# A change to a kernel

A Trainium2 kernel in Tile. Each change is traced through the code before it is run; then its result is given, and at the end why.

## The kernel

This version passes the check below. Parts that the changes do not touch are left out, as marked.

~~~python
import math
from contextlib import ExitStack
import concourse.bass as bass
import concourse.tile as tile
from concourse import mybir
from concourse._compat import with_exitstack
from concourse.masks import make_identity
FP = mybir.dt.float32
AF = mybir.ActivationFunctionType
ALU = mybir.AluOpType
AX = mybir.AxisListType
PSUM = bass.MemoryType.PSUM
P = 128
D = 512
NC = D // P
XH, XHD = 16, 32
IMG = 257
CHUNK = 512
# ... lines 19 to 21 left out
GH = 2
NG = SH // GH
GW = GH * SHD
# ... lines 25 to 30 left out
def general_block(ctx: ExitStack, tc: tile.TileContext, a: dict, out: bass.AP):
# ... lines 32 to 34 left out
    small = ctx.enter_context(tc.tile_pool(name="small", bufs=3))
    aw = ctx.enter_context(tc.tile_pool(name="aw", bufs=2))
    ps_a = ctx.enter_context(tc.tile_pool(name="ps_a", bufs=3, space=PSUM))
    ps_o = ctx.enter_context(tc.tile_pool(name="ps_o", bufs=1, space=PSUM))
    def bank(name, shape=(P, 512)):
        return ps_a.tile(list(shape), FP, tag="a", name=name)
# ... lines 41 to 48 left out
    def inv_sqrt(dst, src):
        m, n = src.shape
        nc.gpsimd.tensor_tensor(dst, src, neghalf[:m, :n], op=ALU.pow)
# ... lines 52 to 68 left out
        for nm in "qkv":
# ... lines 70 to 80 left out
    with ExitStack() as xs:
        ps_s = xs.enter_context(tc.tile_pool(name="ps_x", bufs=1, space=PSUM))
        wp = xs.enter_context(tc.tile_pool(name="xw", bufs=4))
        xc = xs.enter_context(tc.tile_pool(name="xc", bufs=1))
        rowp = xs.enter_context(tc.tile_pool(name="rowp", bufs=2))
        blk = xs.enter_context(tc.tile_pool(name="blk", bufs=2))
        krp = xs.enter_context(tc.tile_pool(name="krp", bufs=3))
        wide = xs.enter_context(tc.tile_pool(name="wide", bufs=3))
        vp_ = xs.enter_context(tc.tile_pool(name="vp_", bufs=5))
        spill = xs.enter_context(tc.tile_pool(name="spill", bufs=1, space=bass.MemoryType.DRAM))
        def load_w(nm):
            t = wp.tile([P, NC, D], FP, tag="w", name=f"w_{nm}")
            nc.sync.dma_start(out=t, in_=a[nm])
            return t
# ... lines 95 to 107 left out
        blocks, tiles = [], []
        m = -(-IMG // 3)
        blocks.append(("img", 0, IMG, [(o, min(m, IMG - o)) for o in range(0, IMG, m)]))
        for l0 in range(IMG, n_ctx, CHUNK):
            n = min(CHUNK, n_ctx - l0)
            blocks.append(("txt", l0, n, [(o, min(P, n - o)) for o in range(0, n, P)]))
        for b, (part, _, _, ts) in enumerate(blocks):
            for j, (o, m) in enumerate(ts):
                tiles.append((b, part, o, m))
        NB, NT = len(blocks), len(tiles)
        firsts = {"img": 0, "txt": len(blocks[0][3])}
        lasts = {"img": firsts["txt"] - 1, "txt": NT - 1}
        widest = {"img": blocks[0][3][0][1], "txt": P}
        tile0 = [0]
        for blk_ in blocks:
            tile0.append(tile0[-1] + len(blk_[3]))
        def row_groups(ts):
            got = []
# ... lines 126 to 131 left out
        ctx_sb, kraw, kdram = {}, {}, {}
        def load_ctx(b, again=""):
            _, l0, n, _ = blocks[b]
            t = blk.tile([P, NC, CHUNK], FP, tag="ctx", name=f"ctx{again}_{b}")
            nc.sync.dma_start(
                out=t[:, :, :n],
                in_=a["ctxT"][:, l0 : l0 + n].rearrange("(c p) l -> p c l", p=P),
            )
            ctx_sb[b] = t
        kw, vw, kb, vb = {}, {}, {}, {}
        qw = load_w("q_w")
# ... lines 143 to 163 left out
        nc.scalar.activation(qsq, q, AF.Square, accum_out=qss)
# ... lines 165 to 168 left out
        qn = xc.tile([P, D], FP, tag="qn", name="qn")
        nc.vector.scalar_tensor_tensor(qn, q, qr, nqw, ALU.mult, ALU.mult)
        qT = {}
        for part in ("img", "txt"):
# ... lines 173 to 179 left out
        sq = {}
        rinv = xc.tile([P, NT], FP, tag="rinv", name="rinv")
        def keys(b, o):
            part, _, n, _ = blocks[b]
            if o == 0:
                kraw[b] = krp.tile([P, NC, CHUNK], FP, tag="kraw", name=f"kraw_{b}")
                sq[b] = wide.tile([P, NC, CHUNK], FP, tag="wide", name=f"sq_{b}")
            kp = bank(f"kp_{b}_{o}")
            for c in range(NC):
                nc.tensor.matmul(
                    kp[:, :n],
                    lhsT=kw[part][:, c, o * P : (o + 1) * P],
                    rhs=ctx_sb[b][:, c, :n],
                    start=(c == 0),
                    stop=(c == NC - 1),
                )
            bias = kb[part][:, o : o + 1]
            nc.scalar.activation(kraw[b][:, o, :n], kp[:, :n], AF.Identity, bias=bias)
            nc.scalar.activation(sq[b][:, o, :n], kp[:, :n], AF.Square, bias=bias)
            if o == NC - 1:
                for w in (2, 1):
                    nc.gpsimd.tensor_tensor(
                        sq[b][:, :w, :n], sq[b][:, :w, :n], sq[b][:, w : 2 * w, :n], op=ALU.add
                    )
                kdram[b] = spill.tile([P, NC, n], FP, tag=f"kd_{b}", name=f"kd_{b}")
                nc.sync.dma_start(out=kdram[b], in_=kraw[b][:, :, :n])
        def key_norms(b):
            ts = blocks[b][3]
            sp = bank(f"ssq_{b}")
            for j, (o, m) in enumerate(ts):
                nc.tensor.matmul(
                    sp[:m, j : j + 1],
                    lhsT=sq[b][:, 0, o : o + m],
                    rhs=ones[:, 0:1],
                    start=True,
                    stop=True,
                )
            ms = small.tile([P, 4], FP, tag="ms", name=f"ms_{b}")
            for j0, j1, m in row_groups(ts):
                nc.vector.tensor_scalar(
                    ms[:m, j0:j1], sp[:m, j0:j1], 1.0 / D, 1e-6, ALU.mult, ALU.add
                )
                inv_sqrt(rinv[:m, tile0[b] + j0 : tile0[b] + j1], ms[:m, j0:j1])
        def scores(t, which):
            b, part, o, m = tiles[t]
            s = ps_s.tile([P, 4, CHUNK], FP, tag="s", name=f"s{which}_{t}")
            for g in range(NC):
                for i in range(4):
                    rows = slice(i * XHD, (i + 1) * XHD)
                    nc.tensor.matmul(
                        s[:m, i, g * P : (g + 1) * P],
                        lhsT=kraw[b][rows, g, o : o + m],
                        rhs=qT[part][rows, g, :],
                        start=True,
                        stop=True,
                    )
            return s
        mx, m_bc = {}, {}
        def largest(t):
            b, part, o, m = tiles[t]
            s = scores(t, "a")
            if t == firsts[part]:
                mx[part] = xc.tile([P, 4, CHUNK], FP, tag=f"mx_{part}", name=f"mx_{part}")
                nc.vector.tensor_scalar(mx[part][:m], s[:m], rinv[:m, t : t + 1], None, ALU.mult)
            else:
                nc.vector.scalar_tensor_tensor(
                    mx[part][:m], s[:m], rinv[:m, t : t + 1], mx[part][:m], ALU.mult, ALU.max
                )
        def query_max(part):
# ... lines 249 to 255 left out
            qm = small.tile([P, XH], FP, tag="qm", name=f"qm_{part}")
            nc.vector.tensor_reduce(qm, tp[:, :, :w], AX.X, ALU.max)
            dg = wide.tile([P, XH, P], FP, tag="wide", name=f"dg_{part}")
# ... lines 259 to 264 left out
            bp = ps_s.tile([P, 4, CHUNK], FP, tag="s", name=f"mb_{part}")
# ... lines 266 to 273 left out
            m_bc[part] = xc.tile([P, 4, CHUNK], FP, tag=f"mb_{part}", name=f"mb_{part}")
            nc.scalar.copy(m_bc[part], bp)
        vv = {}
        def values(t):
            b, part, o, m = tiles[t]
            vv[t] = vp_.tile([P, D], FP, tag="v", name=f"v_{t}")
            vp = bank(f"vp_{t}")
            for c in range(NC):
                nc.tensor.matmul(
                    vp[:m, :],
                    lhsT=ctx_sb[b][:, c, o : o + m],
                    rhs=vw[part][:, c, :],
                    start=(c == 0),
                    stop=(c == NC - 1),
                )
            nc.scalar.copy(vv[t][:m, :], vp[:m, :])
        LAG = 6
        slots = [(b, o) for b in range(NB) for o in range(NC)]
# ... lines 292 to 321 left out
        def load_keys(b):
            n = blocks[b][2]
            kraw[b] = krp.tile([P, NC, CHUNK], FP, tag="kraw", name=f"kback_{b}")
            nc.sync.dma_start(out=kraw[b][:, :, :n], in_=kdram[b])
        lsum, avp = {}, {}
        def weights(t):
            b, part, o, m = tiles[t]
            s = scores(t, "b")
            p = wide.tile([P, 4, CHUNK], FP, tag="wide", name=f"p_{t}")
            nc.vector.scalar_tensor_tensor(
                p[:m], s[:m], rinv[:m, t : t + 1], m_bc[part][:m], ALU.mult, ALU.subtract
            )
            nc.scalar.activation(p[:m], p[:m], AF.Exp)
            if t == firsts[part]:
                lsum[part] = xc.tile([P, 4, CHUNK], FP, tag=f"mx_{part}", name=f"l_{part}")
                nc.gpsimd.tensor_copy(lsum[part][:m], p[:m])
            else:
                nc.gpsimd.tensor_tensor(lsum[part][:m], lsum[part][:m], p[:m], op=ALU.add)
            return p
        def weigh(t, p):
            b, part, o, m = tiles[t]
            if t == firsts[part]:
                avp[part] = ps_o.tile([P, NC, P], FP, tag="o", name=f"av_{part}")
            for g in range(NC):
                for i in range(4):
                    hd = 4 * g + i
                    nc.tensor.matmul(
                        avp[part][i * XHD : (i + 1) * XHD, g, :],
                        lhsT=vv[t][:m, hd * XHD : (hd + 1) * XHD],
                        rhs=p[:m, i, g * P : (g + 1) * P],
                        start=(t == firsts[part] and g == 0),
                        stop=(t == lasts[part] and g == NC - 1),
                        skip_group_check=True,
                    )
        attT = {}
        def finish(part):
            w = widest[part]
            lp = bank(f"lsum_{part}")
# ... lines 360 to 382 left out
        ow = load_w("o_w")
# ... lines 384 to 404 left out
        nc.vector.tensor_tensor(att, attT["txt"], attT["img"], ALU.add)
# ... lines 406 to 410 left out
    ps_s = ctx.enter_context(tc.tile_pool(name="ps_s", bufs=2, space=PSUM))
# ... lines 412 to 442 left out
    for nm in ("shared_gate", "shared_up", "shared_down"):
# ... lines 444 to 455 left out
    def project(g):
        w = groups.pop(g)
        for nm in "qkv":
# ... lines 459 to 461 left out
        got = []
        for nm in "qk":
# ... lines 464 to 474 left out
            for k in range(GH):
                hd = g * GH + k
# ... lines 477 to 484 left out
            got.append(t)
        vp = bank(f"svp_{g}", (P, GW))
        for c in range(NC):
            nc.tensor.matmul(
                vp, lhsT=hT2[:, c, :], rhs=w["v"][0][:, c, :], start=(c == 0), stop=(c == NC - 1)
            )
        v = sa2.tile([P, GW], FP, tag="sv", name=f"sv_{g}")
        nc.vector.tensor_tensor(v, vp, bv[:, g * GW : (g + 1) * GW], ALU.add)
        return (*got, v)
    def attend(g, qt, kt, v):
# ... lines 495 to 497 left out
        nm = small.tile([P, GH], FP, tag="snm", name=f"snm_{g}")
        nc.vector.tensor_reduce(nm, s, AX.X, ALU.max, negate=True)
        p = sa2.tile([P, GH, P], FP, tag="sp", name=f"sp_{g}")
        l = small.tile([P, GH], FP, tag="sl", name=f"sl_{g}")
        for k in range(GH):
            nc.scalar.activation(
                p[:, k, :], s[:, k, :], AF.Exp, bias=nm[:, k : k + 1], accum_out=l[:, k : k + 1]
            )
        rl = small.tile([P, GH], FP, tag="srl", name=f"srl_{g}")
        nc.vector.reciprocal(rl, l)
        tp = bank(f"spt_{g}", (P, GH, P))
# ... lines 509 to 511 left out
        nc.scalar.copy(pt, tp)
        o = bank(f"so_{g}", (P, GH, SHD))
# ... lines 514 to 518 left out
        for k in range(GH):
            hd = g * GH + k
            nc.vector.tensor_scalar(
                ao[:, :, hd * nb : (hd + 1) * nb, :].rearrange("s j b i -> s b j i"),
# ... lines 523 to 528 left out
    for g in range(NG):
        got = project(g)
# ... lines 531 to 540 left out
        if pending is not None:
            attend(*pending)
        pending = (g, *got)
# ... lines 544 to 561 left out
    before = sa.tile([P, E, E], FP, tag="before", name="before")
# ... lines 563 to 572 left out
    def top(t, n, k, name):
# ... lines 574 to 581 left out
        rank = small.tile([P, n], FP, tag=f"rank{n}", name=f"rank_{name}")
        nc.vector.tensor_reduce(rank, gt, AX.X, ALU.add)
        sel = small.tile([P, n], FP, tag=f"sel{n}", name=f"sel_{name}")
        nc.vector.tensor_scalar(sel, rank, float(k), None, ALU.is_lt)
        return sel
    lp = bank("gate_ps")
    for c in range(NC):
        nc.tensor.matmul(
            lp[:, :E], lhsT=hT3[:, c, :], rhs=gw[:, c, :], start=(c == 0), stop=(c == NC - 1)
        )
    prob = sa.tile([P, E], FP, tag="prob", name="prob")
    nc.scalar.activation(prob, lp[:, :E], AF.Sigmoid)
# ... lines 594 to 611 left out
    wsum = small.tile([P, 1], FP, tag="wsum", name="wsum")
    nc.vector.tensor_reduce(wsum, gate, AX.X, ALU.add)
    nc.vector.tensor_scalar(wsum, wsum, 1e-20, None, ALU.add)
    winv = small.tile([P, 1], FP, tag="winv", name="winv")
# ... lines 616 to 618 left out
    sp = ps_s.tile([P, 2, D], FP, tag="s", name="shared_ps")
    for k, nm in enumerate(("shared_gate", "shared_up")):
        for c in range(NC):
            nc.tensor.matmul(
                sp[:, k, :], lhsT=hT3[:, c, :], rhs=shared[nm][:, c, :], start=(c == 0), stop=(c == NC - 1)
            )
    ssig = sa.tile([P, D], FP, tag="ssig", name="ssig")
    nc.scalar.activation(ssig, sp[:, 0, :], AF.Sigmoid)
    nc.vector.tensor_tensor(ssig, ssig, sp[:, 0, :], ALU.mult)
    nc.vector.tensor_tensor(ssig, ssig, sp[:, 1, :], ALU.mult)
    sT = sa.tile([P, NC, P], FP, tag="sT", name="sT")
    def expert_up(e):
        w13, _ = experts[e]
# ... lines 632 to 642 left out
    def expert_down(e, hg):
        _, w2 = experts.pop(e)
        tp = bank(f"hgt_{e}", (P, 2, P))
# ... lines 646 to 648 left out
        nc.scalar.copy(ht, tp)
# ... lines 650 to 665 left out
    expert_down(*pending)
    res = sa.tile([P, D], FP, tag="res", name="res")
    nc.vector.tensor_tensor(res, acc, x2, ALU.add)
    nc.sync.dma_start(out=out, in_=res)
@with_exitstack
def fast_block(ctx: ExitStack, tc: tile.TileContext, a: dict, out: bass.AP, amiss: bass.AP):
    nc = tc.nc
# ... lines 673 to 679 stand in the diff
        return ps_a.tile(list(shape), FP, tag="a", name=name)
    x0 = const.tile([P, D], FP, tag="x0", name="x0")
    nc.sync.dma_start(out=x0, in_=a["x"])
    ident = const.tile([P, P], FP, tag="ident", name="ident")
    make_identity(nc, ident)
    ones = const.tile([P, P], FP, tag="ones", name="ones")
    nc.gpsimd.memset(ones, 1.0)
    neghalf = const.tile([P, 4], FP, tag="neghalf", name="neghalf")
    nc.gpsimd.memset(neghalf, -0.5)
    def inv_sqrt(dst, src):
        m, n = src.shape
        nc.gpsimd.tensor_tensor(dst, src, neghalf[:m, :n], op=ALU.pow)
    def layernorm(dst, src, name):
        st = small.tile([P, 6], FP, tag="ln_st", name=f"st_{name}")
        nc.vector.bn_stats(st, src)
        mv = small.tile([P, 2], FP, tag="ln_mv", name=f"mv_{name}")
        nc.vector.bn_aggr(mv, st)
        ve = small.tile([P, 1], FP, tag="ln_ve", name=f"ve_{name}")
        nc.vector.tensor_scalar(ve, mv[:, 1:2], 1e-5, None, ALU.add)
        rs = small.tile([P, 1], FP, tag="ln_rs", name=f"rs_{name}")
        inv_sqrt(rs, ve)
        return nc.vector.tensor_scalar(dst, src, mv[:, 0:1], rs, ALU.subtract, ALU.mult)
    def transpose4(dst, src, name):
        t = bank(f"tp_{name}", (P, NC, P))
        for c in range(NC):
            nc.tensor.transpose(t[:, c, :], src[:, c * P : (c + 1) * P], ident)
        nc.vector.tensor_copy(dst, t)
    def load_group(g):
        w = {}
        for nm in "qkv":
            t = aw.tile([P, 4, GW], FP, tag=f"w{nm}", name=f"w{nm}_{g}")
            nc.sync.dma_start(out=t, in_=a[f"w{nm}_codes"][g])
            s = aw.tile([P, GW], FP, tag=f"s{nm}", name=f"s{nm}_{g}")
# ... lines 713 to 715 left out
            )
            w[nm] = (t, s)
        return w
    groups = {}
    x1 = const.tile([P, D], FP, tag="x1", name="x1")
    x0ob = const.tile([P, D], FP, tag="x0ob", name="x0ob")
# ... lines 722 to 737 stand in the diff
            t = xc.tile([P, NC], FP, tag=f"col_{nm}", name=f"col_{nm}")
            src = a[nm]
            if len(src.shape) == 1:
                with nc.allow_non_contiguous_dma(reason="a column per chunk of 128 channels"):
                    nc.sync.dma_start(out=t, in_=src.rearrange("(c p) -> p c", p=P))
            else:
                nc.sync.dma_start(out=t, in_=src)
            return t
        blocks, tiles = [], []
        m = -(-IMG // 3)
        blocks.append(("img", 0, IMG, [(o, min(m, IMG - o)) for o in range(0, IMG, m)]))
        for l0 in range(IMG, n_ctx, CHUNK):
            n = min(CHUNK, n_ctx - l0)
            blocks.append(("txt", l0, n, [(o, min(P, n - o)) for o in range(0, n, P)]))
        for b, (part, _, _, ts) in enumerate(blocks):
            for o, m in ts:
                tiles.append((b, part, o, m))
        NB, NT = len(blocks), len(tiles)
        firsts = {"img": 0, "txt": len(blocks[0][3])}
        lasts = {"img": firsts["txt"] - 1, "txt": NT - 1}
        widest = {"img": blocks[0][3][0][1], "txt": P}
        tile0 = [0]
        for blk_ in blocks:
            tile0.append(tile0[-1] + len(blk_[3]))
        def row_groups(ts):
            got = []
            for j, (_, m) in enumerate(ts):
                if got and got[-1][2] == m:
                    got[-1][1] = j + 1
                else:
# ... lines 768 to 826 stand in the diff
                    lhsT=sq[b][:, 0, o : o + m],
                    rhs=ones[:, 0:1],
# ... lines 829 to 840 stand in the diff
            s = ps_s.tile([P, 4, CHUNK], FP, tag="s", name=f"s{which}_{t}")
            for g in range(NC):
                for i in range(4):
                    rows = slice(i * XHD, (i + 1) * XHD)
                    nc.tensor.matmul(
                        s[:m, i, g * P : (g + 1) * P],
                        lhsT=kraw[b][rows, g, o : o + m],
                        rhs=qT[part][rows, g, :],
                        start=True,
                        stop=True,
                    )
            return s
        mx, m_bc, qm = {}, {}, {}
        def largest(t, s):
# ... lines 855 to 861 stand in the diff
            else:
                nc.vector.scalar_tensor_tensor(
                    mx[part][:m], s[:m], rinv[:m, t : t + 1], mx[part][:m], ALU.mult, ALU.max
                )
        def query_max(part, name):
            w = widest[part]
            tp = ps_s.tile([P, XH, P], FP, tag="s", name=f"mt_{name}")
            flat = mx[part].rearrange("p i c -> p (i c)")
            for hd in range(XH):
                nc.tensor.transpose(
                    tp[:, hd, :w], flat[:w, hd * P : (hd + 1) * P], ident[:w, :w]
                )
# ... lines 874 to 882 stand in the diff
                bp = bank(f"mbp_{name}_{i}")
                nc.tensor.matmul(
                    bp,
                    lhsT=ones,
                    rhs=dg[:, 4 * i : 4 * i + 4, :].rearrange("p h q -> p (h q)"),
# ... lines 888 to 921 stand in the diff
            nc.scalar.activation(p[:m], p[:m], AF.Exp)
            return p, s
        def weigh(t, p, first, last):
            b, part, o, m = tiles[t]
            for g in range(NC):
                for i in range(4):
# ... lines 928 to 934 stand in the diff
                        skip_group_check=True,
                    )
        def add_up(lp, p, m, first, last):
            for i in range(4):
                nc.tensor.matmul(
                    lp[i * XHD : (i + 1) * XHD, :],
                    lhsT=ones[:m, :XHD],
                    rhs=p[:m, i, :],
                    start=first,
                    stop=last,
# ... lines 945 to 951 stand in the diff
        transpose4(hT, h, "hx")
        qp = bank("q_ps")
        for c in range(NC):
            nc.tensor.matmul(qp, lhsT=hT[:, c, :], rhs=qw[:, c, :], start=(c == 0), stop=(c == NC - 1))
        q = rowp.tile([P, D], FP, tag="h", name="q")
        nc.vector.tensor_tensor(q, qp, qb, ALU.add)
        qsq = rowp.tile([P, D], FP, tag="h", name="qsq")
        qss = small.tile([P, 1], FP, tag="qss", name="qss")
        nc.scalar.activation(qsq, q, AF.Square, accum_out=qss)
        qms = small.tile([P, 1], FP, tag="qms", name="qms")
# ... lines 962 to 970 stand in the diff
                qk, qn, 1.0 / math.sqrt(XHD), nk[part], ALU.mult, ALU.mult
# ... lines 972 to 1013 stand in the diff
        nc.vector.tensor_tensor(
            att_img.rearrange("p g q -> p (g q)"),
            avp["img"].rearrange("p g q -> p (g q)"),
            rl,
            ALU.mult,
        )
        vbs = small.tile([P, NC], FP, tag="vbs", name="vbs")
        nc.gpsimd.tensor_tensor(vbs, vb["img"], vb["txt"], op=ALU.add)
# ... lines 1022 to 1035 stand in the diff
        UP_TO_DATE = (2, 6)
        lsum = xc.tile([P, 4, CHUNK], FP, tag="ls", name="ls")
        def into_sums(t, p, first):
            m = tiles[t][3]
            if first:
                nc.gpsimd.tensor_copy(lsum[:m], p[:m])
            else:
                nc.gpsimd.tensor_tensor(lsum[:m], lsum[:m], p[:m], op=ALU.add)
        def open_epoch(name):
            avp["txt"] = ps_o.tile([P, NC, P], FP, tag="o", name=f"av_{name}")
            if "av" in kept:
                nc.tensor.matmul(
                    avp["txt"].rearrange("p g q -> p (g q)"),
                    lhsT=ident,
                    rhs=kept["av"],
                    start=True,
                    stop=False,
                    skip_group_check=True,
                )
        def add_kept(lp):
            if "l" in kept:
                nc.tensor.matmul(
                    lp, lhsT=ident, rhs=kept["l"], start=True, stop=False, skip_group_check=True
# ... lines 1059 to 1083 stand in the diff
                pend = None
# ... lines 1085 to 1114 stand in the diff
                groups[1] = load_group(1)
        k, p = pend
        lpt = bank("lpt")
        first = add_kept(lpt)
        add_up(lpt, lsum, P, first, False)
        add_up(lpt, p, tiles[k][3], False, True)
        weigh(k, p, False, True)
        rl = rowp.tile([P, D], FP, tag="h", name="rl_txt")
        att = xc.tile([P, NC, P], FP, tag="hT", name="attT")
        op = bank("o_ps")
        for c in range(NC):
            cs = slice(c * P, (c + 1) * P)
            nc.vector.reciprocal(rl[:, cs], lpt[:, cs])
            nc.vector.tensor_tensor(att[:, c, :], avp["txt"][:, c, :], rl[:, cs], ALU.mult)
            nc.vector.tensor_tensor(att[:, c, :], att[:, c, :], att_img[:, c, :], ALU.add)
            nc.tensor.matmul(op, lhsT=att[:, c, :], rhs=ow[:, c, :], start=(c == 0), stop=(c == NC - 1))
        nc.vector.tensor_tensor(x1, op, x0ob, ALU.add)
        q_new = query_max("txt", "end")
        ex = small.tile([P, XH], FP, tag="ex", name="ex_end")
        nc.vector.tensor_tensor(ex, q_new, qm["txt"], ALU.subtract)
        nc.vector.tensor_tensor(over, over, ex, ALU.max)
    ps_s = ctx.enter_context(tc.tile_pool(name="ps_s", bufs=2, space=PSUM))
    sa = ctx.enter_context(tc.tile_pool(name="sa", bufs=1))
    sa2 = ctx.enter_context(tc.tile_pool(name="sa2", bufs=2))
    ew = ctx.enter_context(tc.tile_pool(name="ew", bufs=WBUFS))
    ffp = ctx.enter_context(tc.tile_pool(name="ffp", bufs=2))
# ... lines 1141 to 1167 left out
    for nm in ("shared_gate", "shared_up", "shared_down"):
# ... lines 1169 to 1180 left out
    def project(g):
        w = groups.pop(g)
        for nm in "qkv":
# ... lines 1184 to 1186 left out
        got = []
        for nm in "qk":
            pp = bank(f"{nm}p_{g}", (P, GH, P))
# ... lines 1190 to 1199 left out
            for k in range(GH):
                hd = g * GH + k
                if nm == "q":
                    nc.vector.tensor_scalar(
                        t[:, k, :], pp[:, k, :], bq[:, hd : hd + 1], qscale, ALU.add, ALU.mult
                    )
                else:
                    nc.scalar.activation(
                        t[:, k, :], pp[:, k, :], AF.Identity, bias=bk[:, hd : hd + 1]
                    )
            got.append(t)
        vp = bank(f"svp_{g}", (P, GW))
        for c in range(NC):
            nc.tensor.matmul(
                vp, lhsT=hT2[:, c, :], rhs=w["v"][0][:, c, :], start=(c == 0), stop=(c == NC - 1)
            )
        v = sa2.tile([P, GW], FP, tag="sv", name=f"sv_{g}")
        nc.vector.tensor_tensor(v, vp, bv[:, g * GW : (g + 1) * GW], ALU.add)
        return (*got, v)
    def attend(g, qt, kt, v):
# ... lines 1220 to 1222 left out
        nm = small.tile([P, GH], FP, tag="snm", name=f"snm_{g}")
        nc.vector.tensor_reduce(nm, s, AX.X, ALU.max, negate=True)
        p = sa2.tile([P, GH, P], FP, tag="sp", name=f"sp_{g}")
        l = small.tile([P, GH], FP, tag="sl", name=f"sl_{g}")
        for k in range(GH):
            nc.scalar.activation(
                p[:, k, :], s[:, k, :], AF.Exp, bias=nm[:, k : k + 1], accum_out=l[:, k : k + 1]
            )
        rl = small.tile([P, GH], FP, tag="srl", name=f"srl_{g}")
        nc.vector.reciprocal(rl, l)
        tp = bank(f"spt_{g}", (P, GH, P))
# ... lines 1234 to 1236 left out
        nc.scalar.copy(pt, tp)
        o = bank(f"so_{g}", (P, GH, SHD))
# ... lines 1239 to 1243 left out
        for k in range(GH):
            hd = g * GH + k
            nc.vector.tensor_scalar(
                ao[:, :, hd * nb : (hd + 1) * nb, :].rearrange("s j b i -> s b j i"),
# ... lines 1248 to 1253 left out
    for g in range(NG):
        got = project(g)
# ... lines 1256 to 1265 left out
        if pending is not None:
            attend(*pending)
        pending = (g, *got)
# ... lines 1269 to 1282 left out
    top_over = small.tile([P, 1], FP, tag="top_over", name="top_over")
    nc.vector.tensor_reduce(top_over, over, AX.X, ALU.max)
    far = small.tile([P, 1], FP, tag="far", name="far")
    nc.vector.tensor_scalar(far, top_over, FAR, None, ALU.is_gt)
    n_far = bank("n_far")
# ... lines 1288 to 1293 left out
    before = sa.tile([P, E, E], FP, tag="before", name="before")
# ... lines 1295 to 1318 left out
    lp = bank("gate_ps")
# ... lines 1320 to 1350 left out
    sp = ps_s.tile([P, 2, D], FP, tag="s", name="shared_ps")
    for k, nm in enumerate(("shared_gate", "shared_up")):
# ... lines 1353 to 1361 left out
    def expert_up(e):
        w13, _ = experts[e]
# ... lines 1364 to 1374 left out
    def expert_down(e, hg):
        _, w2 = experts.pop(e)
# ... lines 1377 to 1401 left out
def tile_block(tc: tile.TileContext, a: dict, out: bass.AP):
    nc = tc.nc
    with tc.tile_pool(name="guard", bufs=1) as gp:
# ... lines 1405 to 1421 left out
    for nm in ("q_w", "k_w", "v_w", "k_img_w", "v_img_w", "o_w"):
        a[nm] = _rows(i[x_ + nm].T)
    for nm in ("q_b", "v_b", "v_img_b", "o_b", "norm_q_w", "norm_k_w", "norm_k_img_w"):
        a[nm] = i[x_ + nm]
    for nm in ("k_b", "k_img_b"):
        a[nm] = i[x_ + nm].reshape(NC, P).T
    for nm in "qkv":
# ... lines 1429 to 1433 left out
    for nm in ("bq", "bk"):
        a[nm] = i[s_ + nm].reshape(SH, SHD).T
    for nm in ("bv", "bo"):
# ... lines 1437 to 1443 left out
    for nm in ("shared_gate", "shared_up", "shared_down"):
# ... lines 1445 to 1463 left out
~~~

## The check

Each version is built for the chip and then run in the instruction-level simulator with its race detector on. The run must end, and the outputs must be finite and agree with the reference within bounds. A version can fail by a data race, a semaphore race, a deadlock, NaN or inf, wrong values, a read of memory that it has not written, or a refusal by the build. The simulator fills memory that was never written with NaN and refuses most reads of bytes that still belong to an earlier tile. Tile gives a tile its slot at its first write; tiles of one tag take their slots in the order in which the code first writes them, while other ready work may be reordered; a deadlock over slots is found when the kernel is built. The race detector takes semaphore waits and drains, with what follows from them, as order. Queue order serves between TensorE's matmuls and transposes, except in the row-tile case below; on another engine it does not order a compute instruction's write after an earlier compute instruction's read, whatever the distance. It also counts as data races, when nothing orders them, two engines on one PSUM bank and 32-partition quadrant, reads included; two matmuls from different row tiles of one tiling mode into one bank and quadrant; and two Pool instructions in which different Q7 cores both read or both write the same 16 partitions, the cores being counted from each operand's start partition. A wait on an engine's compute instruction covers its earlier compute instructions. Most reads of SBUF or PSUM bytes last written under another tensor's name are refused, padding included.

## Change 1, to the kernel above

~~~diff
--- before.py
+++ after.py
@@ -673,7 +673,6 @@
     n_ctx = a["ctxT"].shape[1]
     const = ctx.enter_context(tc.tile_pool(name="const", bufs=1))
     small = ctx.enter_context(tc.tile_pool(name="small", bufs=3))
-    aw = ctx.enter_context(tc.tile_pool(name="aw", bufs=2))
     ps_a = ctx.enter_context(tc.tile_pool(name="ps_a", bufs=3, space=PSUM))
     ps_o = ctx.enter_context(tc.tile_pool(name="ps_o", bufs=1, space=PSUM))
     def bank(name, shape=(P, 512)):
@@ -722,16 +721,14 @@
     over = const.tile([P, XH], FP, tag="over", name="over")
     with ExitStack() as xs:
         ps_s = xs.enter_context(tc.tile_pool(name="ps_x", bufs=1, space=PSUM))
-        wp = xs.enter_context(tc.tile_pool(name="xw", bufs=4))
         xc = xs.enter_context(tc.tile_pool(name="xc", bufs=1))
         rowp = xs.enter_context(tc.tile_pool(name="rowp", bufs=2))
-        blk = xs.enter_context(tc.tile_pool(name="blk", bufs=3))
-        krp = xs.enter_context(tc.tile_pool(name="krp", bufs=2))
-        wide = xs.enter_context(tc.tile_pool(name="wide", bufs=4))
-        mbp = xs.enter_context(tc.tile_pool(name="mbp", bufs=2))
-        vp_ = xs.enter_context(tc.tile_pool(name="vp_", bufs=5))
-        def load_w(nm):
-            t = wp.tile([P, NC, D], FP, tag="w", name=f"w_{nm}")
+        two = xs.enter_context(tc.tile_pool(name="two", bufs=2))
+        early = ExitStack()
+        ep = early.enter_context(tc.tile_pool(name="early", bufs=3, side="right"))
+        def early_tile(name):
+            return ep.tile([P, NC, D], FP, tag="e", name=name)
+        def load_w(nm, t):
             nc.sync.dma_start(out=t, in_=a[nm])
             return t
         def load_cols(nm):
@@ -768,59 +765,64 @@
                     got.append([j, j + 1, m])
             return got
         ctx_sb, kraw = {}, {}
+        HALF = CHUNK // 2
         def load_ctx(b):
-            _, l0, n, _ = blocks[b]
-            t = blk.tile([P, NC, CHUNK], FP, tag="ctx", name=f"ctx_{b}")
+            part, l0, n, _ = blocks[b]
+            t = two.tile([P, NC, CHUNK], FP, tag="ctx", name=f"ctx_{b}")
+            if part == "txt" and n < CHUNK:
+                nc.vector.memset(t[:, :, n:], 0.0)
             nc.sync.dma_start(
                 out=t[:, :, :n],
                 in_=a["ctxT"][:, l0 : l0 + n].rearrange("(c p) l -> p c l", p=P),
             )
             ctx_sb[b] = t
         kw, vw, kb, vb = {}, {}, {}, {}
-        kw["img"] = load_w("k_img_w")
+        kw["img"] = load_w("k_img_w", early_tile("w_k_img_w"))
         load_ctx(0)
         kb["img"] = load_cols("k_img_b")
-        qw = load_w("q_w")
-        rows4 = wide.tile([P, 4, CHUNK], FP, tag="wide", name="rows4")
+        qw = load_w("q_w", early_tile("w_q_w"))
+        rows4 = xc.tile([P, 4, CHUNK], FP, tag="ls", name="rows4")
         for k, nm in enumerate(("q_b", "norm_q_w", "norm_k_img_w", "norm_k_w")):
             nc.sync.dma_start(out=rows4[:, k, :], in_=a[nm].partition_broadcast(P))
         qb, nqw = rows4[:, 0, :], rows4[:, 1, :]
         nk = {"img": rows4[:, 2, :], "txt": rows4[:, 3, :]}
-        kw["txt"] = load_w("k_w")
+        vw["img"] = load_w("v_img_w", early_tile("w_v_img_w"))
+        kw["txt"] = load_w("k_w", xc.tile([P, NC, D], FP, tag="kw", name="w_k_w"))
         kb["txt"] = load_cols("k_b")
         load_ctx(1)
-        vw["txt"] = load_w("v_w")
+        vw["txt"] = load_w("v_w", xc.tile([P, NC, D], FP, tag="vw", name="w_v_w"))
         vb["img"] = load_cols("v_img_b")
         vb["txt"] = load_cols("v_b")
         nc.sync.dma_start(out=x0ob, in_=a["o_b"].partition_broadcast(P))
         nc.gpsimd.tensor_tensor(x0ob, x0ob, x0, op=ALU.add)
+        ow = load_w("o_w", xc.tile([P, NC, D], FP, tag="ow", name="w_o_w"))
         sq = {}
         rinv = xc.tile([P, NT], FP, tag="rinv", name="rinv")
-        def keys(b, o):
-            part, _, n, _ = blocks[b]
+        def img_keys(o):
+            n = blocks[0][2]
             if o == 0:
-                kraw[b] = krp.tile([P, NC, CHUNK], FP, tag="kraw", name=f"kraw_{b}")
-                sq[b] = wide.tile([P, NC, CHUNK], FP, tag="wide", name=f"sq_{b}")
-            kp = bank(f"kp_{b}_{o}")
+                kraw[0] = two.tile([P, NC, CHUNK], FP, tag="kraw", name="kraw_0")
+                sq[0] = xc.tile([P, NC, CHUNK], FP, tag="sq", name="sq_0")
+            kp = bank(f"kp_{o}")
             for c in range(NC):
                 nc.tensor.matmul(
                     kp[:, :n],
-                    lhsT=kw[part][:, c, o * P : (o + 1) * P],
-                    rhs=ctx_sb[b][:, c, :n],
+                    lhsT=kw["img"][:, c, o * P : (o + 1) * P],
+                    rhs=ctx_sb[0][:, c, :n],
                     start=(c == 0),
                     stop=(c == NC - 1),
                 )
-            bias = kb[part][:, o : o + 1]
-            nc.scalar.activation(kraw[b][:, o, :n], kp[:, :n], AF.Identity, bias=bias)
-            nc.scalar.activation(sq[b][:, o, :n], kp[:, :n], AF.Square, bias=bias)
+            bias = kb["img"][:, o : o + 1]
+            nc.scalar.activation(kraw[0][:, o, :n], kp[:, :n], AF.Identity, bias=bias)
+            nc.scalar.activation(sq[0][:, o, :n], kp[:, :n], AF.Square, bias=bias)
             if o == NC - 1:
                 for w in (2, 1):
                     nc.gpsimd.tensor_tensor(
-                        sq[b][:, :w, :n], sq[b][:, :w, :n], sq[b][:, w : 2 * w, :n], op=ALU.add
+                        sq[0][:, :w, :n], sq[0][:, :w, :n], sq[0][:, w : 2 * w, :n], op=ALU.add
                     )
-        def key_norms(b):
-            ts = blocks[b][3]
-            sp = bank(f"ssq_{b}")
+        def key_norms(b, js):
+            ts = [blocks[b][3][j] for j in js]
+            sp = bank(f"ssq_{b}_{js[0]}")
             for j, (o, m) in enumerate(ts):
                 nc.tensor.matmul(
                     sp[:m, j : j + 1],
@@ -829,12 +831,116 @@
                     start=True,
                     stop=True,
                 )
-            ms = small.tile([P, 4], FP, tag="ms", name=f"ms_{b}")
+            ms = small.tile([P, 4], FP, tag="ms", name=f"ms_{b}_{js[0]}")
+            t0 = tile0[b] + js[0]
             for j0, j1, m in row_groups(ts):
                 nc.vector.tensor_scalar(
                     ms[:m, j0:j1], sp[:m, j0:j1], 1.0 / D, 1e-6, ALU.mult, ALU.add
                 )
-                inv_sqrt(rinv[:m, tile0[b] + j0 : tile0[b] + j1], ms[:m, j0:j1])
+                inv_sqrt(rinv[:m, t0 + j0 : t0 + j1], ms[:m, j0:j1])
+        def quarters(w):
+            return {
+                (0, 0): w[:, 0:2, :HALF],
+                (0, 1): w[:, 0:2, HALF:],
+                (1, 0): w[:, 2:4, :HALF],
+                (1, 1): w[:, 2:4, HALF:],
+            }
+        right = {}
+        def weight_sums(kind, w):
+            q = quarters(w)
+            t = xc.tile([P, 3, 2, HALF], FP, tag=f"{kind}t", name=f"{kind}t")
+            t2, t3, t4 = (t[:, k, :, :] for k in range(3))
+            nc.vector.tensor_tensor(t3, q[1, 1], q[0, 1], ALU.subtract)
+            nc.vector.tensor_tensor(q[0, 1], q[0, 1], q[0, 0], ALU.subtract)
+            nc.vector.tensor_tensor(t2, q[1, 1], q[0, 1], ALU.subtract)
+            nc.vector.tensor_tensor(t4, q[1, 0], t2, ALU.subtract)
+            right[kind] = {1: q[0, 0], 2: q[1, 0], 3: q[1, 1], 4: t4, 5: q[0, 1], 6: t2, 7: t3}
+        left = {}
+        def ctx_sums(b):
+            q = quarters(ctx_sb[b])
+            t = xc.tile([P, 4, 2, HALF], FP, tag="xsum", name=f"xs_{b}")
+            s1, s2, s3, s4 = (t[:, k, :, :] for k in range(4))
+            sub = ALU.subtract
+            nc.gpsimd.tensor_tensor(s1, q[0, 1], q[1, 1], op=ALU.add)
+            nc.gpsimd.tensor_tensor(s2, s1, q[0, 0], op=sub)
+            nc.gpsimd.tensor_tensor(s4, q[1, 0], s2, op=sub)
+            nc.gpsimd.tensor_tensor(s3, q[0, 0], q[0, 1], op=sub)
+            left[b] = {1: q[0, 0], 2: q[1, 0], 3: s4, 4: q[1, 1], 5: s1, 6: s2, 7: s3}
+        vv, part_of, banks = {}, {}, {}
+        def product(kind, b, k, first):
+            x, w = left[b][k], right[kind][k]
+            if first:
+                banks[kind] = bank(f"{kind}p{k}_{b}", (P, 2, HALF))
+            t = banks[kind]
+            for h in range(2):
+                hs = slice(h * P, (h + 1) * P)
+                for c in range(2):
+                    lhs, rhs = (w[:, c, hs], x[:, c, :]) if kind == "k" else (x[:, c, hs], w[:, c, :])
+                    nc.tensor.matmul(
+                        t[:, h, :],
+                        lhsT=lhs,
+                        rhs=rhs,
+                        start=(first and h == 0 and c == 0),
+                        stop=(h == 1 and c == 1),
+                        skip_group_check=True,
+                    )
+            return t
+        def piece(kind, nm):
+            t = part_of[kind, nm] = xc.tile([P, 2, HALF], FP, tag=f"{kind}{nm}", name=f"{kind}{nm}")
+            return t
+        def finish_quarter(kind, b, i, j, t, more):
+            if kind == "v":
+                dst = vv[b][:, 2 * i : 2 * i + 2, j * HALF : (j + 1) * HALF]
+                if more is None:
+                    nc.scalar.copy(dst, t)
+                else:
+                    nc.vector.tensor_tensor(dst, t, more, ALU.add)
+                return
+            for h in range(2):
+                o = 2 * j + h
+                dst = kraw[b][:, o, i * HALF : (i + 1) * HALF]
+                bias = kb["txt"][:, o : o + 1]
+                if more is None:
+                    nc.scalar.activation(dst, t[:, h, :], AF.Identity, bias=bias)
+                else:
+                    nc.vector.scalar_tensor_tensor(
+                        dst, t[:, h, :], bias, more[:, h, :], ALU.add, ALU.add
+                    )
+        def squares(b, i):
+            ks = slice(i * HALF, (i + 1) * HALF)
+            if i == 0:
+                sq[b] = xc.tile([P, NC, CHUNK], FP, tag="sq", name=f"sq_{b}")
+            nc.scalar.activation(sq[b][:, :, ks], kraw[b][:, :, ks], AF.Square)
+            for w in (2, 1):
+                nc.gpsimd.tensor_tensor(
+                    sq[b][:, :w, ks], sq[b][:, :w, ks], sq[b][:, w : 2 * w, ks], op=ALU.add
+                )
+        def step(b, k):
+            for kind in "kv":
+                if k == 1:
+                    if kind == "k":
+                        kraw[b] = two.tile([P, NC, CHUNK], FP, tag="kraw", name=f"kraw_{b}")
+                    else:
+                        vv[b] = two.tile([P, NC, D], FP, tag="v", name=f"v_{b}")
+                    nc.scalar.copy(piece(kind, "p1"), product(kind, b, 1, True))
+                elif k == 2:
+                    finish_quarter(kind, b, 0, 0, product(kind, b, 2, False), None)
+                elif k == 6:
+                    t = product(kind, b, 6, True)
+                    nc.vector.tensor_tensor(piece(kind, "z"), t, part_of[kind, "p1"], ALU.add)
+                elif k == 5:
+                    t = product(kind, b, 5, True)
+                    nc.vector.tensor_tensor(piece(kind, "w"), t, part_of[kind, "z"], ALU.add)
+                elif k == 3:
+                    finish_quarter(kind, b, 0, 1, product(kind, b, 3, False), part_of[kind, "z"])
+                elif k == 7:
+                    finish_quarter(kind, b, 1, 1, product(kind, b, 7, True), part_of[kind, "w"])
+                elif k == 4:
+                    finish_quarter(kind, b, 1, 0, product(kind, b, 4, False), part_of[kind, "z"])
+            if k == 3:
+                squares(b, 0)
+            if k == 4:
+                squares(b, 1)
         qT = {}
         def scores(t, which):
             b, part, o, m = tiles[t]
@@ -855,7 +961,7 @@
             b, part, o, m = tiles[t]
             if t == firsts[part]:
                 if part == "img":
-                    mx[part] = wide.tile([P, 4, CHUNK], FP, tag="wide", name="mx_img")
+                    mx[part] = early_tile("mx_img")
                 else:
                     mx[part] = xc.tile([P, 4, CHUNK], FP, tag="mx", name="mx_txt")
                 nc.vector.tensor_scalar(mx[part][:m], s[:m], rinv[:m, t : t + 1], None, ALU.mult)
@@ -874,9 +980,8 @@
             q_m = xc.tile([P, XH], FP, tag=f"qm_{name}", name=f"qm_{name}")
             nc.vector.tensor_reduce(q_m, tp[:, :, :w], AX.X, ALU.max)
             return q_m
-        def on_all(q_m, name):
-            dg = wide.tile([P, XH, P], FP, tag="wide", name=f"dg_{name}")
-            t = mbp.tile([P, 4, CHUNK], FP, tag="mb", name=f"mb_{name}")
+        def on_all(q_m, dst, name, d=None):
+            dg = two.tile([P, XH, P], FP, tag="p", name=f"dg_{name}")
             for i in range(4):
                 for hd in range(4 * i, 4 * i + 4):
                     nc.vector.tensor_scalar(dg[:, hd, :], ident, q_m[:, hd : hd + 1], None, ALU.mult)
@@ -888,34 +993,34 @@
                     start=True,
                     stop=True,
                 )
-                nc.scalar.copy(t[:, i, :], bp)
-            return t
-        vv = {}
-        def values(t):
-            b, part, o, m = tiles[t]
-            if part == "txt":
-                vv[t] = vp_.tile([P, D], FP, tag="v", name=f"v_{t}")
-            elif t == firsts[part]:
-                vimg = wide.tile([P, 4, CHUNK], FP, tag="wide", name="v_img")
-                for k in range(len(blocks[b][3])):
-                    vv[t + k] = vimg[:, k, :]
+                if d is not None:
+                    r = slice(i * XHD, (i + 1) * XHD)
+                    nc.vector.scalar_tensor_tensor(
+                        d[r, :], bp[r, :], -1.0, dst[r, i, :], ALU.mult, ALU.add
+                    )
+                nc.scalar.copy(dst[:, i, :], bp)
+            if d is not None:
+                nc.scalar.activation(d, d, AF.Exp)
+        def img_values(t):
+            _, _, o, m = tiles[t]
+            if t == 0:
+                vv[0] = early_tile("v_img")
             vp = bank(f"vp_{t}")
             for c in range(NC):
                 nc.tensor.matmul(
                     vp[:m, :],
-                    lhsT=ctx_sb[b][:, c, o : o + m],
-                    rhs=vw[part][:, c, :],
+                    lhsT=ctx_sb[0][:, c, o : o + m],
+                    rhs=vw["img"][:, c, :],
                     start=(c == 0),
                     stop=(c == NC - 1),
                 )
-            nc.scalar.copy(vv[t][:m, :], vp[:m, :])
+            nc.scalar.copy(vv[0][:m, t, :], vp[:m, :])
         lsum, avp = {}, {}
-        fresh = {"l": True, "av": True}
         kept = {}
         def weights(t):
             b, part, o, m = tiles[t]
             s = scores(t, "b")
-            p = wide.tile([P, 4, CHUNK], FP, tag="wide", name=f"p_{t}")
+            p = two.tile([P, 4, CHUNK], FP, tag="p", name=f"p_{t}")
             nc.vector.scalar_tensor_tensor(
                 p[:m], s[:m], rinv[:m, t : t + 1], m_bc[part][:m], ALU.mult, ALU.subtract
             )
@@ -928,7 +1033,7 @@
                     hd = 4 * g + i
                     nc.tensor.matmul(
                         avp[part][i * XHD : (i + 1) * XHD, g, :],
-                        lhsT=vv[t][:m, hd * XHD : (hd + 1) * XHD],
+                        lhsT=vv[b][:m, t - tile0[b], hd * XHD : (hd + 1) * XHD],
                         rhs=p[:m, i, g * P : (g + 1) * P],
                         start=(first and g == 0),
                         stop=(last and g == NC - 1),
@@ -945,7 +1050,7 @@
                     skip_group_check=True,
                 )
         for o in range(NC):
-            keys(0, o)
+            img_keys(o)
         h = rowp.tile([P, D], FP, tag="h", name="h_x")
         layernorm(h, x0, "x")
         hT = xc.tile([P, NC, P], FP, tag="hT", name="hT_x")
@@ -962,9 +1067,10 @@
         nc.vector.tensor_scalar(qms, qss, 1.0 / D, 1e-6, ALU.mult, ALU.add)
         qr = small.tile([P, 1], FP, tag="qr", name="qr")
         inv_sqrt(qr, qms)
-        qn = xc.tile([P, D], FP, tag="qn", name="qn")
+        qn = xc.tile([P, D], FP, tag="kept_l", name="qn")
         nc.vector.scalar_tensor_tensor(qn, q, qr, nqw, ALU.mult, ALU.mult)
-        keys(1, 0)
+        for t in range(tile0[1]):
+            img_values(t)
         for part in ("img", "txt"):
             qk = rowp.tile([P, D], FP, tag="h", name=f"qk_{part}")
             nc.vector.scalar_tensor_tensor(
@@ -972,42 +1078,53 @@
             )
             qT[part] = xc.tile([P, NC, P], FP, tag=f"qT_{part}", name=f"qT_{part}")
             transpose4(qT[part], qk, f"q_{part}")
-        vw["img"] = load_w("v_img_w")
+        key_norms(0, [0, 1, 2])
         load_ctx(2)
-        key_norms(0)
-        keys(1, 1)
+        ctx_sums(1)
+        weight_sums("k", kw["txt"])
+        weight_sums("v", vw["txt"])
+        step(1, 1)
         largest(0, scores(0, "a"))
-        keys(1, 2)
+        step(1, 2)
+        step(1, 6)
         largest(1, scores(1, "a"))
-        keys(1, 3)
+        step(1, 5)
         largest(2, scores(2, "a"))
+        step(1, 3)
+        step(1, 7)
+        qm["img"] = query_max("img", "img")
+        key_norms(1, [0, 1])
+        step(1, 4)
+        m_bc["img"] = early_tile("mb_img")
+        m_bc["txt"] = xc.tile([P, 4, CHUNK], FP, tag="mb", name="mb_txt")
+        on_all(qm["img"], m_bc["img"], "img")
+        ctx_sums(2)
         t1 = tile0[1]
         n1 = len(blocks[1][3])
-        values(t1)
-        qm["img"] = query_max("img", "img")
-        key_norms(1)
-        m_bc["img"] = on_all(qm["img"], "img")
-        for k in range(n1):
-            largest(t1 + k, scores(t1 + k, "a"))
-            if k + 1 < n1:
-                values(t1 + k + 1)
-        qm["txt"] = query_max("txt", "t0")
-        for t in range(tile0[1]):
-            values(t)
-        m_bc["txt"] = on_all(qm["txt"], "t0")
-        ow = load_w("o_w")
+        largest(t1, scores(t1, "a"))
+        key_norms(1, [2, 3])
         avp["img"] = ps_o.tile([P, NC, P], FP, tag="o", name="av_img")
         lp = None
-        got = None
-        for t in range(tile0[1] + 1):
-            nxt = weights(t) if t < tile0[1] else None
-            if got is not None:
-                k, m = t - 1, tiles[t - 1][3]
-                if lp is None:
-                    lp = bank("l_img")
-                add_up(lp, got[0], m, k == 0, k == lasts["img"])
-                weigh(k, got[0], k == 0, k == lasts["img"])
+        def img_weigh(t, p):
+            m = tiles[t][3]
+            add_up(lp, p, m, t == 0, t == lasts["img"])
+            weigh(t, p, t == 0, t == lasts["img"])
+        largest(t1 + 1, scores(t1 + 1, "a"))
+        got = weights(0)[0]
+        largest(t1 + 2, scores(t1 + 2, "a"))
+        lp = bank("l_img")
+        for t in range(1, tile0[1]):
+            nxt = weights(t)[0]
+            if t == 1:
+                largest(t1 + 3, scores(t1 + 3, "a"))
+            img_weigh(t - 1, got)
             got = nxt
+        qm["txt"] = query_max("txt", "t0")
+        step(2, 1)
+        img_weigh(lasts["img"], got)
+        step(2, 2)
+        on_all(qm["txt"], m_bc["txt"], "t0")
+        step(2, 6)
         rl = rowp.tile([P, D], FP, tag="h", name="rl_img")
         nc.vector.reciprocal(rl, lp)
         att_img = xc.tile([P, NC, P], FP, tag="att_img", name="att_img")
@@ -1022,14 +1139,7 @@
         nc.gpsimd.tensor_tensor(
             att_img, att_img, vbs.unsqueeze(2).to_broadcast([P, NC, P]), op=ALU.add
         )
-        def close_epoch(name):
-            d = rowp.tile([P, D], FP, tag="h", name=f"dm_{name}")
-            for i in range(4):
-                r = slice(i * XHD, (i + 1) * XHD)
-                nc.vector.tensor_tensor(
-                    d[r, :], m_bc["txt"][r, i, :], m_new[r, i, :], ALU.subtract
-                )
-            nc.scalar.activation(d, d, AF.Exp)
+        def close_epoch(name, d):
             for nm, src in (("l", lpt), ("av", avp["txt"].rearrange("p g q -> p (g q)"))):
                 kept[nm] = xc.tile([P, D], FP, tag=f"kept_{nm}", name=f"kept_{nm}_{name}")
                 nc.vector.tensor_tensor(kept[nm], src, d, ALU.mult)
@@ -1059,25 +1169,22 @@
                 )
             return "l" not in kept
         open_epoch("t0")
+        early.close()
+        aw = ctx.enter_context(tc.tile_pool(name="aw", bufs=2, side="right"))
         epoch_first = t1
         pend = None
-        switch = {}
-        for blk_i, e in enumerate(UP_TO_DATE):
-            switch[tile0[e + 1] - 1] = blk_i
         due = None
+        SLOTS = (((1,), (2,)), ((6,), ()), ((5,), (3,)), ((7,), (4,)))
         for t in range(t1, NT):
             b, part, o, m = tiles[t]
             j = t - tile0[b]
-            if b + 1 < NB:
-                keys(b + 1, j)
-            if t >= t1 + n1:
-                values(t)
-            if j == 0 and b > 1:
-                key_norms(b)
-            if j == 0 and b + 2 < NB and b > 1:
-                load_ctx(b + 2)
-            if j == 0 and b == 1:
-                load_ctx(3)
+            front, back = SLOTS[j] if b + 1 < NB else ((), ())
+            if b == 1:
+                front, back = ((), (5,), (), (7,))[j], ((), (3,), (), (4,))[j]
+            for k in front:
+                step(b + 1, k)
+            if b > 1 and j == 1:
+                key_norms(b, [2, 3])
             if due == t:
                 k, p = pend
                 weigh(k, p, False, True)
@@ -1085,30 +1192,42 @@
                 lpt = bank(f"lpt_{t}")
                 first = add_kept(lpt)
                 add_up(lpt, lsum, P, first, True)
-                close_epoch(f"{t}")
-                m_bc["txt"] = m_new
+                close_epoch(f"{t}", d)
                 open_epoch(f"{t}")
                 epoch_first = t
                 due = None
             p, s = weights(t)
             if t >= t1 + n1:
                 largest(t, s)
-            if t != NT - 1:
-                into_sums(t, p, t == epoch_first)
             if pend is not None:
                 k, pk = pend
                 weigh(k, pk, "av" not in kept and k == epoch_first, False)
             pend = (t, p)
-            if t in switch:
+            for k in back:
+                step(b + 1, k)
+            if due == t + 1:
+                d = rowp.tile([P, D], FP, tag="h", name=f"dm_{t}")
+                on_all(q_new, m_bc["txt"], f"t{t}", d)
+            if j == 3:
+                if b + 1 < NB:
+                    key_norms(b + 1, [0, 1])
+                if b + 2 < NB:
+                    ctx_sums(b + 2)
+                if b + 3 < NB:
+                    load_ctx(b + 3)
+            if j == 0 and b == 1:
+                load_ctx(3)
+            if t != NT - 1:
+                into_sums(t, p, t == epoch_first)
+            if j == len(blocks[b][3]) - 1 and b in UP_TO_DATE:
                 q_new = query_max("txt", f"t{t}")
-                if switch[t] == 0:
+                if b == UP_TO_DATE[0]:
                     nc.vector.tensor_tensor(over, q_new, qm["txt"], ALU.subtract)
                 else:
                     ex = small.tile([P, XH], FP, tag="ex", name=f"ex_{t}")
                     nc.vector.tensor_tensor(ex, q_new, qm["txt"], ALU.subtract)
                     nc.vector.tensor_tensor(over, over, ex, ALU.max)
                 qm["txt"] = q_new
-                m_new = on_all(q_new, f"t{t}")
                 due = t + 2
             if b == NB - 4 and j == 0:
                 groups[0] = load_group(0)
~~~

### Trace

1. The diff, hunk by hunk.
   - Pools: `aw` moves later and to the right side. `xw`, `blk`, `krp`, `wide`, `mbp` and `vp_` go. `two` (bufs=2) and `early` (bufs=3, right side) come, and `xc` stays at bufs=1.
   - Loads: `load_w(nm, t)` takes its tile. Image weights go to `early` tag "e". `k_w`, `v_w` and `o_w` go to `xc` tags "kw", "vw", "ow". `rows4` goes to tag "ls".
   - `load_ctx` gains a VectorE memset of the tail. `img_keys` replaces `keys`, and `key_norms` takes `js`.
   - New functions: `weight_sums` (tags "kt", "vt"), `ctx_sums` ("xsum"), `product` (tag "a" banks), `piece` (tag `f"{kind}{nm}"`), `finish_quarter`, `squares`, `step`.
   - `mx_img`, `v_img` and `mb_img` go to `early`. `on_all` writes into a given tile and may fill `d`.
   - The prologue and main loop are re-timed, and `close_epoch` takes `d`.

2. Are the seven products the right ones? Let A be ctx as [token, channel]: A11=q[0,0], A21=q[0,1], A12=q[1,0], A22=q[1,1].
   - `s1`=A21+A22, `s2`=s1-A11, `s4`=A12-s2, `s3`=A11-A21.
   - For the weights, `t3`=B22-B12, q[0,1] becomes B12-B11, `t2`=B22-(B12-B11), and `t4`=B21-t2.
   - C11=P1+P2, and z=P1+P6. w=z+P5, C12=P5+P3+z, and C22=P7+w. C21=P7+P4+z, where `t4` carries the flipped sign.
   - These match `finish_quarter`'s four calls, so the algebra holds.

3. Do the written bits serve? `start=(first and h == 0 and c == 0)` clears the 2 KiB bank once. The h=1, c=0 matmul finds clear bits and overwrites, and c=1 adds. `product(..., False)` then adds onto P1, P5 or P7, after the copy (P1) or the VectorE adds (P5, P7) have read the bank. The Trainium skill's PSUM page says a matmul without first_mm overwrites where the bit is clear and adds where it is set. The output [128, 2, 256] fp32 is 2 KiB, one bank. This closes.

4. PSUM slots of tag "a", three of them.
   - `step(2,1)` holds kp1 and vp1 while `l_img` is live: three in all.
   - `step(2,2)` then ends the first two before `on_all` asks for more.
   - At j=1, products 6 are read at once, so `key_norms` and `lpt` find room.
   - Between steps 7 and 4 in the prologue only `ssq_1_0` is added.
   - With ps_x at 4 banks, ps_a at 3 and ps_o at 1, the total is 8. No fault here.

5. `early`, three slots. `w_k_img_w`, `w_q_w` and `w_v_img_w` load first. `v_img` needs the first slot, whose last reader is `img_keys(3)`. `mx_img` needs the q weights gone, which `q_ps` finishes reading. `mb_img` needs `w_v_img_w` gone, and `img_values` precedes it. The order works.

6. `two`, tags with two slots.
   - ctx_3 is loaded at b=1, j=0, after every step(1,k).
   - kraw_2 is written after kraw_0's last scores, in `weights(2)`.
   - v_3 is first written in the back step of b=2, j=0, after `weigh` of block 1's last tile.
   - For tag "p", `dg_t{t}` comes after `weigh(t-1)` and `into_sums` of t-1, with only p_t live. All close.

7. `xc`, bufs=1, tag by tag.
   - "ls": `rows4` is last read by the `qk` scaling, and `lsum` is written later.
   - "kept_l": `qn` is finished by then.
   - "sq": sq_2 is first written in step(2,3), after `key_norms(1, [2, 3])`.
   - "xsum": `xs_3` is written after step(2,4).
   - `piece` computes its tag as `tag=f"{kind}{nm}"`. The calls give "p1", "z" and "w" for kinds "k" and "v", so the tags are "kp1", "kz", "kw", "vp1", "vz", "vw".
   - Two of these already exist in the same pool: `xc.tile([P, NC, D], FP, tag="kw", name="w_k_w")` and `tag="vw", name="w_v_w"`.

8. Does the shared tag matter, given that the k_w tile and the piece are live together? Follow the first trip.
   - `w_k_w` takes the only "kw" slot at its DMA.
   - `right["k"]` keeps slices of it: 1:q[0,0], 2:q[1,0], 3:q[1,1], 5:q[0,1].
   - step(1,1) reads q[0,0], step(1,2) reads q[1,0], and step(1,6) reads `t2`.
   - step(1,5) runs `product("k", 1, 5, True)` into bank kp5_1. Then `nc.vector.tensor_tensor(piece(kind, "w"), t, part_of[kind, "z"], ALU.add)` is the first write of a new tile of tag "kw". It needs the slot of `w_k_w`.

9. When can `w_k_w` be released? Its accessors include `product("k", 1, 3, False)`, reading q[1,1], and every step(b,1), (b,2), (b,5), (b,3) up to b=NB-1.
   - `product("k", 1, 3, False)` writes bank kp5_1, which the blocked add must read first. So it waits on that add (write after read).
   - The add waits for the release of `w_k_w`, which waits for that product. This is a closed cycle within two steps.
   - The "vw" add closes the same cycle with `w_v_w`.
   - Could other ready work free it? No: the product itself is a reader of the tile, and no reordering takes it past the read of P5.
   - Could the tag refer to another pool? No: both calls are on `xc`, opened with bufs=1, and `tag` is spelled out in each.

10. Remaining places, briefly.
    - `d[r, :]` reads bp and the old `dst` rows before `nc.scalar.copy` overwrites them, all on one quadrant, and only `bp` is in PSUM.
    - GpSimd's new operands are all in SBUF.
    - `key_norms(b, [2, 3])` needs four tiles in the last block. The value of n_ctx is not printed, so this stays open; it would fail as an index error at build.
    - Closing `early` before `aw` opens on the right side comes after its tiles' last uses.

11. Forecast. The products, bits, banks and other tags trace clean. The tag collision "kw"/"vw" in a one-slot pool is certain on every schedule: the first write of piece "w" in step(1,5) waits for a weight tile whose own later reader waits for that write. The deadlock over slots should be found when the kernel is built. The open question about the last block's tile count rests on an unprinted value and ranks below it.

Verdict before the run: it deadlocks (chance of passing: 3 in 100).

### Result

The version deadlocked.

~~~text
DeadlockException: Deadlock detected!
Tile ctx_3_796 (needed by I-797, InstDMACopy from kernel.py::774) is waiting for a slot of tag 'ctx' of pool 'two' (bufs=2); all of that tag's slots are held by ctx_1_119, ctx_2_243.
Tile xs_2_468 (needed by I-469, InstTensorTensor from kernel.py::864) is waiting for a slot of tag 'xsum' of pool 'xc' (bufs=1); all of that tag's slots are held by xs_1_245.
Tile kw_343 (needed by I-344, InstTensorTensor from kernel.py::933) is waiting for a slot of tag 'kw' (without tag= or offset=, a tile's tag is its name) of pool 'xc' (bufs=1); all of that tag's slots are held by w_k_w_115.
Tile vw_350 (needed by I-351, InstTensorTensor from kernel.py::933) is waiting for a slot of tag 'vw' (without tag= or offset=, a tile's tag is its name) of pool 'xc' (bufs=1); all of that tag's slots are held by w_v_w_121.
Tile vp7_1_392 (needed by I-393, InstMatmult from kernel.py::879) is waiting for a slot of tag 'a' of pool 'ps_a' (bufs=3); all of that tag's slots are held by kp5_1_338, kp7_1_385, vp5_1_345.
Tile sa_4_499 (needed by I-500, InstMatmult from kernel.py::951) is waiting for a slot of tag 's' of pool 'ps_x' (bufs=1); all of that tag's slots are held by sa_3_473.
If the tiles on a line above must be live at the same time, raise bufs= for their tag or give some of them another tag.
  line 1579, in kernel: with tile.TileContext(nc) as tc:
~~~

## Trying a fix

Steps 8 and 9 found it: kw_343 (I-344) waits for the slot of w_k_w_115, and vw_350 (I-351) for that of w_v_w_121. The piece needs another slot; p1's is free after step 6's add, so it serves without further SBUF.

~~~diff
--- before.py
+++ after.py
@@ -931,9 +931,9 @@
                 elif k == 5:
                     t = product(kind, b, 5, True)
-                    nc.vector.tensor_tensor(piece(kind, "w"), t, part_of[kind, "z"], ALU.add)
+                    nc.vector.tensor_tensor(piece(kind, "p1"), t, part_of[kind, "z"], ALU.add)
                 elif k == 3:
                     finish_quarter(kind, b, 0, 1, product(kind, b, 3, False), part_of[kind, "z"])
                 elif k == 7:
-                    finish_quarter(kind, b, 1, 1, product(kind, b, 7, True), part_of[kind, "w"])
+                    finish_quarter(kind, b, 1, 1, product(kind, b, 7, True), part_of[kind, "p1"])
                 elif k == 4:
                     finish_quarter(kind, b, 1, 0, product(kind, b, 4, False), part_of[kind, "z"])
~~~

The sum w now takes the slot of tag "kp1" or "vp1", whose last reader is the add of product 6, issued earlier. Product 7 reads w before the next block writes P1, so no cycle remains, and no SBUF is added. The other waits in the message appear to follow from the blocked adds. The unprinted tile count of the last block and a second fault behind the build stop remain the risks. Chance of passing: 77 in 100.

The patched version passed the check.

The pass confirms that the tag collision was the fault and that the other waits followed from it; the patched version was not run on a chip. The patch cures the fault and keeps the whole change. The copy of the next block's P1 must now wait for the reads of w in step(b, 7). `piece` still builds its tags by f-string, so `"w"` would collide again.

## Why change 1 failed

Tiles of one tag in one pool share its slots, whatever their names, shapes or uses, and a tile gets its slot at its first write. With bufs=1 that write must wait until the older tile's last use is done, so neither can run where a use of the older tile itself waits for that write. Before the change, `k_w` and `v_w` lay in pool `xw` under tag "w" with bufs=4, and no `piece` existed.

On a chip. The build stops while the instructions are being ordered, so no program exists and nothing reaches a chip.

The trace in hindsight. The forecast was right, by the right cause. Step 7 found the shared tags, and steps 8 and 9 decided it.

Step 4's count of 8 banks (4 + 3 + 1) holds. Step 10 left open whether the last block has four tiles, as `n_ctx` is not printed. The patched version keeps `key_norms(b, [2, 3])`, so its pass settles that doubt for the tested shape.

To carry over. When a change adds tags to a pool, expand every tag that is computed, as by an f-string, and compare it with all the tags of that pool. For each match, count the tiles that must be live together against bufs. Where older tiles hold every slot, one of them must have its last use without waiting for the newer tile's first write.
